# A change to a kernel

A Trainium2 kernel in raw Bass. Each change is traced through the code before it is run; then its result is given, and at the end why.

## The inputs

From the reference program:

~~~python
kernel_name = 'mk_seq_preln_d2_jaxref_r4_9c5523'
~~~

The reference program's inputs, by name, type and shape:

~~~text
L0_attn_x: float32 [16, 512, 256]
L0_attn_Wq: float32 [256, 256]
L0_attn_bq: float32 [256]
L0_attn_Wk: float32 [256, 256]
L0_attn_bk: float32 [256]
L0_attn_Wv: float32 [256, 256]
L0_attn_bv: float32 [256]
L0_attn_Wo: float32 [256, 256]
L0_attn_bo: float32 [256]
L0_ffn_W_r: float32 [256, 256]
L0_ffn_W_k: float32 [256, 256]
L0_ffn_W_v: float32 [256, 256]
L0_ffn_mu_r: float32 [256]
L0_ffn_mu_k: float32 [256]
L1_attn_q_w: float32 [256, 256]
L1_attn_k_w: float32 [256, 256]
L1_attn_v_w: float32 [256, 256]
L1_attn_o_w: float32 [256, 256]
L1_ffn_wf: float32 [256, 256]
L1_ffn_uf: float32 [256, 256]
L1_ffn_bf: float32 [256]
L1_ffn_wi: float32 [256, 256]
L1_ffn_ui: float32 [256, 256]
L1_ffn_bi: float32 [256]
L1_ffn_wc: float32 [256, 256]
L1_ffn_uc: float32 [256, 256]
L1_ffn_bc: float32 [256]
L1_ffn_wo: float32 [256, 256]
L1_ffn_uo: float32 [256, 256]
L1_ffn_bo: float32 [256]
L1_ffn_in_c: float32 [256]
~~~

## The kernel

This version passes the check below.

~~~python
import concourse.bass as bass
from concourse import mybir
from contextlib import ExitStack
TERM = 16
Q_TERMS = (0, 1, 2, 0, 1, 0)
K_TERMS = (0, 0, 0, 1, 1, 2)
ROW_EXTRA = 6 * TERM
ROWS_ALIBI = 6
ROW_MAX = ROW_EXTRA + ROWS_ALIBI
ROWS = ROW_MAX + 2
W_NAMES = ("q0", "k0", "v0", "o0", "fr", "fk", "fv", "q1", "k1", "v1", "o1",
           "wf", "uf", "wi", "ui", "wc", "uc", "wo", "uo")
COL_NAMES = ("bq", "bk", "mu_r", "mu_k", "bf", "bi", "bc", "in_c")
ROW_NAMES = ("bv", "bo", "bo_rnn")
FIRST_WEIGHTS = 3
BEATS = 32
HALF_MAX = 20
LOOP_START = 2
B_TOTAL = 16
DENSE_BANKS = 3
LAST_BUFFERS = 8
def _steps():
    table = [[[] for _ in range(BEATS)] for _ in (0, 1)]
    def put(slot, beat, kind, layer, off, index=0):
        table[slot][beat].append((kind, layer, off, index))
    for slot in (0, 1):
        e_layer, e_off, m_layer, m_off = SLOTS[slot]
        p_layer, p_off, pm_layer, pm_off = SLOTS[1 - slot]
        before = 0 if slot else -1
        put(slot, 2, "back", p_layer, p_off + before, 3)
        for g in range(3):
            put(slot, 8 * g + 11, "back", e_layer, e_off, g)
        put(slot, 0, "maxT", pm_layer, pm_off + before, 1)
        put(slot, HALF_MAX, "maxT", m_layer, m_off, 0)
    put(0, 2, "norm1", 0, 1)
    put(0, 3, "unit1", 0, 1)
    for k in (0, 1):
        put(0, k, "v", 1, -1, k)
        put(0, 3 + k, "onT", 1, -2, k)
        put(0, 5 + k, "proj", 1, -2, k)
        put(0, 6 + k, "nT1", 0, 1, k)
        put(0, 10 + k, "nT4", 1, -2, k)
        put(0, 25 + 2 * k, "zo", 1, -2, k)
    put(0, 6, "norm4", 1, -2)
    put(0, 7, "unit4", 1, -2)
    for k, beat in enumerate((8, 9, 17, 18)):
        put(0, beat, "qk", 0, 1, k)
        put(0, beat + 2, "mid", 0, 1, k)
    for k, beat in enumerate((11, 13, 15, 19, 21, 23)):
        put(0, beat, "gates", 1, -2, k)
        put(0, beat + 1, "gates_end", 1, -2, k)
    put(0, 24, "recur", 1, -2, 0)
    put(0, 25, "recur", 1, -2, 1)
    for k in (0, 1):
        put(1, 3 + k, "onT", 0, 0, k)
        put(1, 5 + k, "proj", 0, 0, k)
        put(1, 8 + 4 * k, "v", 0, 1, k)
        put(1, 10 + k, "nT2", 0, 0, k)
        put(1, 14 + k, "fk", 0, 0, k)
        put(1, 16 + k, "fr", 0, 0, k)
        put(1, 18 + k, "fv", 0, 0, k)
        put(1, 23 + k, "nT3", 0, 0, k)
    put(1, 6, "norm2", 0, 0)
    put(1, 7, "unit2", 0, 0)
    put(1, 12, "mix", 0, 0, 0)
    put(1, 13, "mix", 0, 0, 1)
    put(1, 19, "norm3", 0, 0)
    put(1, 20, "unit3", 0, 0)
    for k in range(4):
        put(1, 25 + k, "qk", 1, 0, k)
        put(1, 27 + k, "mid", 1, 0, k)
    return table
SLOTS = ((0, 0, 1, -1), (1, -1, 0, 1))
BANKED = ("v", "onT", "proj", "nT1", "nT2", "nT3", "nT4", "gates", "zo", "qk", "fk", "fr", "fv", "back", "maxT")
STEPS = _steps()
ORDER = [s for slot in STEPS for beat in slot for s in beat if s[0] in BANKED]
PLACE = {s: n for n, s in enumerate(ORDER)}
assert len(PLACE) == len(ORDER)
IN_TURN = -(-len(ORDER) // DENSE_BANKS) * DENSE_BANKS
ORDER += [None] * (IN_TURN - len(ORDER))
OTHER_EXP = (-2, 1)
OTHER_MAX = (-2, 1)
MAX_COUNTS = (
    (0, 0, 0, 0, 0, 0, 1, 0, 1, 1, 1, 2, 1, 2, 1, 2, 1, 2, 1, 2, 1, 2, 1, 2, 1, 2, 0, 1, 1, 1, 1, 1),
    (1, 1, 1, 1, 1, 2, 1, 0, 0, 1, 1, 2, 0, 0, 1, 2, 2, 2, 1, 0, 0, 1, 0, 1, 1, 2, 2, 2, 1, 1, 1, 0))
assert all(len(c) == BEATS and sum(c) == 32 and sum(c[:HALF_MAX]) >= 16 for c in MAX_COUNTS)
def max_units(slot, beat):
    edge = sum(MAX_COUNTS[slot][:beat])
    units = range(edge, edge + MAX_COUNTS[slot][beat])
    return units[:1], units[1:]
PER_SEQ = dict(x_in=16, res_in=16, bias_added=1, x2_stored=16, x2_in=16, x3_stored=16, zo_stored=16,
               shifted_a=4, shifted=4, square=2, ffn_out=2, keep=1, new=1, state=1)
for _n in "1234":
    PER_SEQ.update({"stats" + _n: 4, "moments" + _n: 4, "eps" + _n: 1, "rstd" + _n: 1, "normed" + _n: 4,
                    f"nT{_n}_full": 2, f"nT{_n}_out": 2})
for _l in "01":
    PER_SEQ.update({k + _l: n for k, n in dict(
        v_full=2, v_out=2, onT_full=2, onT_out=2, proj_full=2, proj_out=2, qk_full=4, qk_high=4, qk_out=4,
        qk_mid=4, qk_low=4, back_full=4, recip=4, back_out=4, maxT_full=2, maxT_out=2, max_high=2, max_low=2,
        av_full=16, av_out=4,
        q_stored=16, k_stored=16, stack_lo=144, stack_hi=144, rows_lo=32, rows_hi=32).items()})
for _l in "01":
    for _b in "ab":
        PER_SEQ.update({k + _b + _l: 32 for k in ("max_full", "max_out", "score_full", "exp_out")})
PER_SEQ.update(gates_full1=6, gates_out1=6, zo_full1=2, zo_out1=2, fk_full0=2, fk_out0=2, fr_full0=2, fr_out0=2,
               fv_full0=2, fv_out0=2)
def freed_by(step):
    kind, layer, _, index = step
    name = kind + "_out" if kind[0] == "n" else f"{kind}_out{layer}"
    signals = [(name, index + 1)]
    if kind == "nT2":
        signals.append(("shifted_a", 2 * index + 2))
    return signals
def sequence_stack_kernel(nc, x, weights, columns, rows, ident_f, ident_b, causal, extra_q, extra_k, out):
    fp32, bf16 = mybir.dt.float32, mybir.dt.bfloat16
    ALU, ACT = mybir.AluOpType, mybir.ActivationFunctionType
    AX_X = mybir.AxisListType.X
    B, S, D = x.shape
    assert B == B_TOTAL
    H, HD = 16, 16
    V_HEAD = HD + 1
    V_ROW = V_HEAD * (H - 1) + 32
    NT = S // 128
    NC = D // 128
    EPS = 1e-5
    SCALE = float(HD) ** -0.5
    parts_dram = [[nc.dram_tensor(f"parts_{n}{layer}", (3, NC * 128, S), bf16, kind="Internal").ap() for n in "qk"]
                  for layer in (0, 1)]
    x2_dram = nc.dram_tensor("x_after_layer0", (B, S, D), fp32, kind="Internal").ap()
    x3_dram = nc.dram_tensor("x_after_attention1", (B, S, D), fp32, kind="Internal").ap()
    zo_dram = nc.dram_tensor("output_gate_input", (B, S, D), fp32, kind="Internal").ap()
    ctx = ExitStack()
    with ctx:
        def sb(name, shape, dt=fp32):
            return ctx.enter_context(nc.sbuf_tensor(name, shape, dt))
        W = sb("W", [128, len(W_NAMES), NC, D])
        col = sb("col", [128, len(COL_NAMES), NC])
        half = sb("half", [128, 2, NC])
        one_minus = sb("one_minus", [128, 2, NC])
        row = sb("row", [128, len(ROW_NAMES), D])
        idf = sb("idf", [128, 128])
        idb = sb("idb", [128, 128], bf16)
        msk = sb("msk", [128, 128], bf16)
        zero_col = sb("zero_col", [128, 1])
        x_sb = sb("x_sb", [128, NT, D])
        xres = [sb("xres0", [128, NT, D]), sb("xres1", [128, NT, D])]
        stat = sb("stat", [128, NT, 6])
        mom = sb("mom", [128, NT, 2])
        var_eps = sb("var_eps", [128, NT])
        minus_half = sb("minus_half", [128, NT])
        rstd = sb("rstd", [128, NT])
        eps = sb("eps", [128, NT])
        credit_cell = sb("credit_cell", [128, 2 + LAST_BUFFERS])
        wait_cell = sb("wait_cell", [128, 2])
        h_sb = sb("h_sb", [128, NT, D])
        on = [sb("on0", [128, NT, D]), sb("on1", [128, NT, D])]
        hT = sb("hT", [128, NC, S + 1])
        hN = sb("hN", [128, NC, S])
        rest = sb("rest", [128, 2, S])
        parts = sb("parts", [128, 2, 3, NC, S], bf16)
        Qs = [sb(f"Qs{n}", [128, H, S], bf16) for n in (0, 1)]
        Ks = [sb(f"Ks{n}", [128, H, S], bf16) for n in (0, 1)]
        V = [sb(f"V{n}", [128, NT, V_ROW]) for n in (0, 1)]
        mx = [sb(f"mx{n}", [128, 2, NT, 8]) for n in (0, 1)]
        mparts = sb("mparts", [128, NT, 2, 8], bf16)
        mT = sb("mT", [16, S], bf16)
        P = sb("P", [128, 2, 4, S])
        oT = sb("oT", [128, S])
        rcp = sb("rcp", [128, NT, 4])
        mix = sb("mix", [128, 2, NC, S])
        act2 = sb("act2", [128, NC, S])
        gate_r = sb("gate_r", [128, NT, D])
        c2 = sb("c2", [128, NC, S])
        SC = ctx.enter_context(nc.psum_tensor("SC", [128, 2, S], fp32))
        MX = ctx.enter_context(nc.psum_tensor("MX", [128, 2, S], fp32))
        AV = ctx.enter_context(nc.psum_tensor("AV", [128, S], fp32))
        DN = ctx.enter_context(nc.psum_tensor("DN", [128, DENSE_BANKS, S], fp32))
        sem = {n: ctx.enter_context(nc.semaphore(n)) for n in PER_SEQ}
        for n in ("consts_in", "weights_in", "state_weights", "memsets", "halves", "state_set", "cu_full", "cu_out",
                  "zsum", "ztanh", "zfinal",
                  *(f"z_{n}{p}" for n in ("in", "stored") for p in range(LAST_BUFFERS))):
            sem[n] = ctx.enter_context(nc.semaphore(n))
        def w(name):
            return W[:, W_NAMES.index(name), :, :]
        def c_(name, c):
            i = COL_NAMES.index(name)
            return col[:, i, c:c + 1]
        credited = ("state", "x3_stored", *(f"z_stored{p}" for p in range(LAST_BUFFERS)))
        class Turn:
            def __init__(self, eng):
                self.eng, self.n, self.i = eng, {}, None
            def done(self, ins, name, by=1):
                self.n[name] = self.n.get(name, 0) + by
                ins.then_inc(sem[name], by)
            def need(self, name, off, n):
                value = self.i * PER_SEQ[name] + (off * PER_SEQ[name] + n + (name in credited))
                if isinstance(value, int):
                    value = min(value, B * PER_SEQ[name] + (name in credited))
                else:
                    assert (LOOP_START + off) * PER_SEQ[name] + n + (name in credited) > 0, name
                if not isinstance(value, int) or value > 0:
                    self.eng.wait_ge(sem[name], value)
            def has(self, off):
                return not isinstance(self.i, int) or 0 <= self.i + off < B
            def steps(self, slot, beat):
                for step in STEPS[slot][beat]:
                    if self.has(step[2]):
                        yield step
            def run(self, body, behind={}):
                for i in range(-1, LOOP_START):
                    self.i = i
                    body()
                    if i in behind:
                        behind[i]()
                self.n = {}
                with self.eng.Fori(LOOP_START, B - 1) as i:
                    self.i = i
                    body()
                for name, n in self.n.items():
                    assert n == PER_SEQ[name], (name, n, PER_SEQ[name])
                for i in (B - 1, B, B + 1):
                    self.i = i
                    body()
        def bank(step):
            return DN[:, PLACE[step] % DENSE_BANKS, :]
        def heads_of_V(layer, k):
            tiles = V[layer][:, 2 * k:2 * k + 2, 0:V_HEAD * H]
            return tiles.rearrange("p t (h d) -> p t h d", d=V_HEAD)[:, :, :, 0:HD]
        def token_tiles(ap):
            return ap.rearrange("p (t d) -> p t d", d=D)
        def dram(ap, i):
            if isinstance(i, int):
                return ap[i].rearrange("(t p) d -> p t d", p=128)
            return ap[bass.ds(i, 1)].rearrange("o (t p) d -> p (o t) d", p=128)
        def gate_in(p):
            return Ks[p // 4][:].rearrange("p h n -> p (h n)").bitcast(fp32)[:, p % 4 * NT * D:(p % 4 + 1) * NT * D]
        def x_last(p):
            return Qs[p // 4][:].rearrange("p h n -> p (h n)").bitcast(fp32)[:, p % 4 * NT * D:(p % 4 + 1) * NT * D]
        block = ctx.enter_context(nc.Block())
        @block.sync
        def _(sp):
            by_feature = weights.rearrange("w (c p) n -> p w c n", p=128)
            for dst, src in ((W[:, 0:FIRST_WEIGHTS], by_feature[:, 0:FIRST_WEIGHTS]),
                             (col[:], columns),
                             (idf[:], ident_f), (idb[:], ident_b), (msk[:], causal),
                             (Qs[0][ROW_EXTRA:ROWS], extra_q[0]), (Qs[1][ROW_EXTRA:ROWS], extra_q[1]),
                             (Ks[0][ROW_EXTRA:ROWS], extra_k), (Ks[1][ROW_EXTRA:ROWS], extra_k)):
                sp.dma_start(dst, src).then_inc(sem["consts_in"], 16)
            for r in range(len(ROW_NAMES)):
                sp.dma_start(row[:, r, :], rows[r:r + 1, :].partition_broadcast(128)).then_inc(sem["consts_in"], 16)
            sp.dma_start(W[:, FIRST_WEIGHTS:], by_feature[:, FIRST_WEIGHTS:]).then_inc(sem["weights_in"], 16)
            t = Turn(sp)
            where = {}
            def at(off):
                return where[off]
            def store_parts(layer, off, sides=(0, 1)):
                for side in sides:
                    t.need(f"qk_low{layer}", off, 2 * side + 2)
                    t.done(sp.dma_start(parts_dram[layer][side].rearrange("t (c p) n -> p t c n", p=128),
                                        parts[:, side]), "qk"[side] + f"_stored{layer}", 16)
            def load_stack(layer, off, hi):
                if hi:
                    for b in "ab":
                        t.need(f"score_full{b}{layer}", off - 1, 32)
                else:
                    t.need(f"q_stored{layer}", off, 16)
                    t.need(f"k_stored{layer}", off, 16)
                heads = slice(8 * hi, 8 * hi + 8)
                for side in (0, 1):
                    src = parts_dram[layer][side]
                    dst = (Qs, Ks)[side][layer]
                    runs = ([(k, p, 1) for k, p in enumerate(K_TERMS)] if side
                            else [(0, 0, 3), (3, 0, 2), (5, 0, 1)])
                    for k, p, m in runs:
                        t.done(sp.dma_start(dst[TERM * k:TERM * (k + m), heads],
                                            src[p:p + m].rearrange("t (d h) n -> (t d) h n", h=H)[:, heads]),
                               ("stack_lo", "stack_hi")[hi] + str(layer), 16)
            def load_max_rows(layer, off, hi):
                t.need(f"maxT_out{layer}", off, hi + 1)
                for part in (0, 1):
                    t.done(sp.dma_start(Qs[layer][ROW_MAX + part:ROW_MAX + part + 1, 8 * hi:8 * hi + 8],
                                        mT[8 * part:8 * part + 8, :]), ("rows_lo", "rows_hi")[hi] + str(layer), 16)
            def load_last(n):
                p = n % LAST_BUFFERS
                sp.dma_start(token_tiles(gate_in(p)), dram(zo_dram, n)).then_inc(sem[f"z_in{p}"], 16)
                sp.dma_start(token_tiles(x_last(p)), dram(x3_dram, n)).then_inc(sem[f"z_in{p}"], 16)
            def first_of_last_pass():
                for b in "ab":
                    for layer in (0, 1):
                        sp.wait_ge(sem[f"score_full{b}{layer}"], 32 * B)
                        sp.wait_ge(sem[f"max_full{b}{layer}"], 32 * B)
                sp.wait_ge(sem["x3_stored"], 16 * LAST_BUFFERS + 1)
                sp.wait_ge(sem["zo_stored"], 16 * LAST_BUFFERS)
                for n in range(LAST_BUFFERS):
                    load_last(n)
            def slot0():
                if t.has(0):
                    load_max_rows(0, 0, 1)
                if t.has(-1):
                    load_stack(1, -1, 1)
                if t.has(0):
                    t.need("x2_stored", -1, 16)
                    t.done(sp.dma_start(xres[0][:], dram(x, at(0))), "res_in", 16)
                if t.has(1):
                    store_parts(0, 1, (0,))
                if t.has(-1):
                    load_max_rows(1, -1, 0)
                if t.has(-2):
                    t.need("proj_out1", -2, 2)
                    t.done(sp.dma_start(dram(x3_dram, at(-2)), xres[1][:]), "x3_stored", 16)
                if t.has(1):
                    store_parts(0, 1, (1,))
                    load_stack(0, 1, 0)
                if t.has(-2):
                    t.need("zo_out1", -2, 2)
                    t.done(sp.dma_start(dram(zo_dram, at(-2)), gate_r[:]), "zo_stored", 16)
            def slot1():
                if t.has(-1):
                    load_max_rows(1, -1, 1)
                if t.has(1):
                    load_stack(0, 1, 1)
                    load_max_rows(0, 1, 0)
                if t.has(-1):
                    t.need("x3_stored", -2, 16)
                    t.done(sp.dma_start(xres[1][:], dram(x2_dram, at(-1))), "x2_in", 16)
                if t.has(0):
                    t.need("normed3", 0, 4)
                    t.done(sp.dma_start(dram(x2_dram, at(0)), xres[0][:]), "x2_stored", 16)
                    store_parts(1, 0)
                    load_stack(1, 0, 0)
            def turn():
                for off in (-2, -1, 0):
                    where[off] = t.i + off if isinstance(t.i, int) else sp.snap(t.i + off)
                if isinstance(t.i, int) and t.i == B + 1:
                    first_of_last_pass()
                slot0()
                slot1()
            t.run(turn)
            sp.wait_ge(sem["x3_stored"], 16 * B + 1)
            sp.wait_ge(sem["zo_stored"], 16 * B)
            for n in range(LAST_BUFFERS, B):
                sp.wait_ge(sem[f"z_stored{n % LAST_BUFFERS}"], 16 * (n // LAST_BUFFERS) + 1)
                load_last(n)
            for p in range(LAST_BUFFERS):
                sp.wait_ge(sem[f"z_stored{p}"], 16 * (B // LAST_BUFFERS) + 1)
        @block.gpsimd
        def _(pool):
            pool.wait_ge(sem["memsets"], N_MEMSETS)
            pool.wait_ge(sem["consts_in"], CONSTS)
            t = Turn(pool)
            def step(kind, layer, off, k):
                if kind[:4] == "norm":
                    n = kind[4]
                    t.need("moments" + n, off, 4)
                    t.done(pool.tensor_tensor(var_eps[:], mom[:, :, 1], eps[:], ALU.add), "eps" + n)
                    t.need("eps" + n, off, 1)
                    t.done(pool.tensor_tensor(rstd[:], var_eps[:], minus_half[:], ALU.pow), "rstd" + n)
                elif kind == "mid":
                    side, c = k // 2, k % 2
                    t.need(f"qk_mid{layer}", off, k + 1)
                    if k == 3:
                        for b in "ab":
                            t.need(f"score_full{b}{layer}", off - 1, 16)
                    t.done(pool.tensor_tensor(parts[:, side, 2, c, :], rest[:, k % 2, :], parts[:, side, 1, c, :],
                                              ALU.subtract), f"qk_low{layer}")
                elif kind == "fk":
                    t.need("fk_out0", off, k + 1)
                    t.done(pool.tensor_tensor(act2[:, k, :], act2[:, k, :], act2[:, k, :], ALU.mult), "square")
            def turn():
                for slot in (0, 1):
                    for beat in range(BEATS):
                        if slot == 0 and beat == 20 and t.has(0):
                            t.need("res_in", 0, 16)
                            for tt in range(NT):
                                ins = pool.tensor_tensor(xres[0][:, tt, :], xres[0][:, tt, :], row[:, 1, :], ALU.add)
                            t.done(ins, "bias_added")
                        for s in t.steps(slot, beat):
                            step(*s)
            t.run(turn)
            pool.wait_ge(sem["cu_out"], 2)
            with pool.Fori(0, B // LAST_BUFFERS) as i:
                for p in range(LAST_BUFFERS):
                    pool.wait_ge(sem[f"z_in{p}"], 32 * i + 32)
                    pool.tensor_tensor(gate_in(p), gate_in(p), h_sb[:].rearrange("p t d -> p (t d)"), ALU.add)\
                        .then_inc(sem["zsum"], 1)
        @block.scalar
        def _(act):
            act.dma_start(x_sb[:], dram(x, 0)).then_inc(sem["x_in"], 16)
            act.wait_ge(sem["memsets"], N_MEMSETS)
            act.wait_ge(sem["consts_in"], CONSTS)
            act.wait_ge(sem["halves"], N_HALVES)
            t = Turn(act)
            def exp_unit(layer, off, u):
                g, kt, pair = u // 8, u // 2 % 4, u % 2
                if u >= 4 and pair == 0:
                    t.need(f"av_full{layer}", off, u // 2 - 1)
                elif pair == 0:
                    t.need(f"av_full{1 - layer}", off + OTHER_EXP[layer], 15 + u // 2)
                n = queries(layer, kt)
                for a in (0, 1):
                    t.need(f"score_full{'ab'[a]}{layer}", off, u + 1)
                    t.done(act.activation(P[:, kt % 2, 2 * pair + a, 0:n], SC[:, a, 0:n], ACT.Exp, scale=SCALE),
                           f"exp_out{'ab'[a]}{layer}")
            def unload(layer, off, g):
                if g:
                    t.need(f"back_full{layer}", off, g)
                else:
                    t.need(f"back_full{1 - layer}", off + OTHER_EXP[layer], 4)
                t.need(f"av_full{layer}", off, 4 * g + 4)
                t.done(act.activation(oT[:], AV[:], ACT.Copy), f"av_out{layer}")
            def step(kind, layer, off, k):
                o = bank((kind, layer, off, k)) if kind in BANKED else None
                both = slice(2 * k, 2 * k + 2)
                if kind in ("onT", "nT1", "nT2", "nT3", "nT4"):
                    tag = str(layer) if kind == "onT" else ""
                    t.need(kind + "_full" + tag, off, k + 1)
                    dst = hN[:, k, :] if kind in ("nT1", "nT3") else hT[:, k, 1:S + 1]
                    t.done(act.activation(dst, o, ACT.Copy), kind + "_out" + tag)
                    if kind == "nT2":
                        for m in (1, 0):
                            t.done(act.activation(mix[:, m, k, :], o, ACT.Copy, scale=c_(("mu_r", "mu_k")[m], k)),
                                   "shifted_a")
                elif kind == "qk":
                    side, c = k // 2, k % 2
                    t.need(f"qk_full{layer}", off, k + 1)
                    bias = c_(("bq", "bk")[side], c) if layer == 0 else zero_col[:]
                    t.done(act.activation(parts[:, side, 0, c, :], o, ACT.Identity, bias=bias), f"qk_high{layer}")
                elif kind == "maxT":
                    t.need(f"maxT_full{layer}", off, k + 1)
                    t.done(act.activation(mT[:], o[0:16, :].bitcast(bf16)[:, 0:S], ACT.Copy), f"maxT_out{layer}")
                elif kind == "v" and layer == 1:
                    t.need("v_full1", off, k + 1)
                    t.done(act.activation(heads_of_V(1, k), o.rearrange("p (t h d) -> p t h d", t=2, d=HD), ACT.Copy),
                           "v_out1")
                elif kind == "mid":
                    t.need(f"qk_out{layer}", off, k + 1)
                    t.done(act.activation(parts[:, k // 2, 1, k % 2, :], rest[:, k % 2, :], ACT.Copy), f"qk_mid{layer}")
                elif kind == "fr":
                    if k == 0:
                        t.need("zo_stored", off - 2, 16)
                    t.need("fr_full0", off, k + 1)
                    t.done(act.activation(gate_r[:, both, :], token_tiles(o), ACT.Tanh, scale=0.5), "fr_out0")
                elif kind == "gates_end":
                    gate, c = k // 2, k % 2
                    o = bank(("gates", layer, off, k))
                    t.need("gates_full1", off, k + 1)
                    dst, bias, scale = ((mix[:, 0, c, :], half[:, 0, c:c + 1], 0.5),
                                        (mix[:, 1, c, :], half[:, 1, c:c + 1], 0.5),
                                        (act2[:, c, :], c_("bc", c), 1.0))[gate]
                    t.done(act.activation(dst, o, ACT.Tanh, bias=bias, scale=scale), "gates_out1")
                elif kind == "zo":
                    t.need("zo_full1", off, k + 1)
                    t.done(act.activation(gate_r[:, both, :], token_tiles(o), ACT.Copy), "zo_out1")
            def turn():
                for slot in (0, 1):
                    e_layer, e_off, _, _ = SLOTS[slot]
                    p_layer, p_off, _, _ = SLOTS[1 - slot]
                    before = 0 if slot else -1
                    if slot == 0 and t.has(0) and t.has(1):
                        t.need("normed1", 0, 4)
                        t.done(act.dma_start(x_sb[:], dram(x, t.i + 1 if isinstance(t.i, int) else act.snap(t.i + 1))),
                               "x_in", 16)
                    for beat in range(BEATS):
                        if t.has(e_off):
                            exp_unit(e_layer, e_off, beat)
                        if beat == 1 and t.has(p_off + before):
                            unload(p_layer, p_off + before, 3)
                        if beat in (9, 17, 25) and t.has(e_off):
                            unload(e_layer, e_off, beat // 8 - 1)
                        for s in t.steps(slot, beat):
                            step(*s)
            t.run(turn)
            with act.Fori(0, B // LAST_BUFFERS) as i:
                numbers = [act.snap(LAST_BUFFERS * i + p) for p in range(LAST_BUFFERS)]
                def store(p):
                    act.wait_ge(sem["zfinal"], LAST_BUFFERS * i + p + 1)
                    act.dma_start(dram(out, numbers[p]), token_tiles(x_last(p))).then_inc(sem[f"z_stored{p}"], 16)
                for p in range(LAST_BUFFERS):
                    act.wait_ge(sem["zsum"], LAST_BUFFERS * i + p + 1)
                    act.activation(gate_in(p), gate_in(p), ACT.Tanh).then_inc(sem["ztanh"], 1)
                    if p:
                        store(p - 1)
                store(LAST_BUFFERS - 1)
        @block.vector
        def _(dve):
            for buf, value in ((hT[:, :, 0:1], 0.0), (zero_col[:], 0.0), (V[0][:], 1.0), (V[1][:], 1.0), (minus_half[:], -0.5), (c2[:], 0.0), (eps[:], EPS)):
                dve.memset(buf, value).then_inc(sem["memsets"], 1)
            for i, n in enumerate(credited[1:]):
                dve.memset(credit_cell[:, i:i + 1], 0.0).then_inc(sem[n], 1)
            dve.wait_ge(sem["memsets"], N_MEMSETS)
            dve.wait_ge(sem["consts_in"], CONSTS)
            i_mu, i_f = COL_NAMES.index("mu_r"), COL_NAMES.index("bf")
            dve.tensor_scalar(one_minus[:], col[:, i_mu:i_mu + 2, :], -1.0, 1.0, ALU.mult, ALU.add).then_inc(sem["halves"], 1)
            dve.tensor_scalar(half[:], col[:, i_f:i_f + 2, :], 0.5, None, ALU.mult).then_inc(sem["halves"], 1)
            for c in range(NC):
                dve.tensor_scalar(c2[:, c, :], c2[:, c, :], c_("in_c", c), 2.0, ALU.add, ALU.mult).then_inc(sem["halves"], 1)
            dve.wait_ge(sem["halves"], N_HALVES)
            dve.memset(credit_cell[:, 1 + LAST_BUFFERS:2 + LAST_BUFFERS], 0.0).then_inc(sem["state"], 1)
            def halve_state_weights():
                dve.wait_ge(sem["weights_in"], 16)
                for name in ("uf", "ui", "uc", "uo"):
                    dve.tensor_scalar(w(name), w(name), 0.5, None, ALU.mult).then_inc(sem["state_weights"], 1)
            t = Turn(dve)
            def stats(n, off, src, tiles):
                for tt in tiles:
                    t.done(dve.bn_stats(stat[:, tt, :], src[:, tt, :]), "stats" + n)
            def moments(n, off):
                t.need("stats" + n, off, 4)
                dve.memset(wait_cell[:, 1:2], 0.0)
                for tt in range(NT):
                    t.done(dve.bn_aggr(mom[:, tt, :], stat[:, tt, :]), "moments" + n)
            def normed(n, off, src):
                t.need("rstd" + n, off, 1)
                for tt in range(NT):
                    t.done(dve.tensor_scalar(h_sb[:, tt, :], src[:, tt, :], mom[:, tt, 0:1], rstd[:, tt:tt + 1],
                                             ALU.subtract, ALU.mult), "normed" + n)
            def max_unit(layer, off, u):
                pair, qt = u // 4, u % 4
                for a in (0, 1):
                    t.need(f"max_full{'ab'[a]}{layer}", off, u + 1)
                    h = 2 * (pair % 4) + a
                    t.done(dve.reduce_max(mx[layer][:, pair // 4, qt, h:h + 1], MX[:, a, 0:keys(layer, qt)], axis=AX_X),
                           f"max_out{'ab'[a]}{layer}")
            def max_parts(layer, off, hi):
                for b in "ab":
                    t.need(f"max_out{b}{layer}", off, 16 * (hi + 1))
                t.done(dve.tensor_scalar(mparts[:, :, 0, :], mx[layer][:, hi], -1.0, None, ALU.mult), f"max_high{layer}")
                t.need(f"max_high{layer}", off, hi + 1)
                t.done(dve.scalar_tensor_tensor(mparts[:, :, 1, :], mx[layer][:, hi], -1.0, mparts[:, :, 0, :],
                                                ALU.mult, ALU.subtract), f"max_low{layer}")
            def step(kind, layer, off, k):
                o = bank((kind, layer, off, k)) if kind in BANKED else None
                both = slice(2 * k, 2 * k + 2)
                if kind == "v" and layer == 0:
                    t.need("v_full0", off, k + 1)
                    for a in (0, 1):
                        ins = dve.tensor_tensor(heads_of_V(0, k)[:, a],
                                                o[:, a * D:(a + 1) * D].rearrange("p (h d) -> p h d", d=HD),
                                                row[:, 0, :].rearrange("p (h d) -> p h d", d=HD), ALU.add)
                    t.done(ins, "v_out0")
                elif kind == "qk":
                    side, c = k // 2, k % 2
                    t.need(f"qk_high{layer}", off, k + 1)
                    if k >= 2:
                        t.need(f"qk_low{layer}", off, k - 1)
                    bias = c_(("bq", "bk")[side], c) if layer == 0 else zero_col[:]
                    t.done(dve.scalar_tensor_tensor(rest[:, k % 2, :], o, bias, parts[:, side, 0, c, :],
                                                    ALU.add, ALU.subtract), f"qk_out{layer}")
                elif kind == "back":
                    t.need(f"back_full{layer}", off, k + 1)
                    if k:
                        t.need(f"back_out{layer}", off, k)
                    else:
                        t.need(f"back_out{1 - layer}", off + OTHER_EXP[layer], 4)
                    back = o.rearrange("p (t h m) -> p t h m", h=4, m=32)
                    t.done(dve.reciprocal(rcp[:], back[:, :, :, HD]), f"recip{layer}")
                    t.need(f"recip{layer}", off, k + 1)
                    t.done(dve.tensor_tensor(
                        on[layer][:, :, 4 * HD * k:4 * HD * (k + 1)].rearrange("p t (h d) -> p t h d", d=HD),
                        back[:, :, :, 0:HD], rcp[:].unsqueeze(3).to_broadcast([128, NT, 4, HD]), ALU.mult),
                        f"back_out{layer}")
                elif kind == "proj":
                    if k == 0:
                        t.need("x2_in", off, 16) if layer else t.need("bias_added", off, 1)
                    t.need(f"proj_full{layer}", off, k + 1)
                    t.done(dve.tensor_tensor(xres[layer][:, both, :], token_tiles(o), xres[layer][:, both, :], ALU.add),
                           f"proj_out{layer}")
                    t.need(f"proj_out{layer}", off, k + 1)
                    stats("24"[layer], off, xres[layer], (2 * k, 2 * k + 1))
                elif kind[:4] == "norm":
                    if kind == "norm1":
                        t.need("x_in", off, 16)
                        stats("1", off, x_sb, range(NT))
                    moments(kind[4], off)
                elif kind[:4] == "unit":
                    normed(kind[4], off, x_sb if kind[4] == "1" else xres[layer])
                elif kind == "mix":
                    t.need("nT2_out", off, 2)
                    t.need("shifted_a", off, 3 + k)
                    m = 1 - k
                    for c in range(NC):
                        t.done(dve.scalar_tensor_tensor(mix[:, m, c, :], hT[:, c, 0:S], one_minus[:, m, c:c + 1],
                                                        mix[:, m, c, :], ALU.mult, ALU.add), "shifted")
                elif kind == "fk":
                    t.need("fk_full0", off, k + 1)
                    t.done(dve.tensor_scalar(act2[:, k, :], o, 0.0, None, ALU.max), "fk_out0")
                elif kind == "fv":
                    t.need("fv_full0", off, k + 1)
                    t.need("fr_out0", off, k + 1)
                    t.done(dve.scalar_tensor_tensor(gate_r[:, both, :], gate_r[:, both, :], 1.0, token_tiles(o),
                                                    ALU.add, ALU.mult), "fv_out0")
                    t.need("fv_out0", off, k + 1)
                    t.done(dve.scalar_tensor_tensor(xres[0][:, both, :], gate_r[:, both, :], 0.5, xres[0][:, both, :],
                                                    ALU.mult, ALU.add), "ffn_out")
                    t.need("ffn_out", off, k + 1)
                    stats("3", off, xres[0], (2 * k, 2 * k + 1))
                elif kind == "recur":
                    if k == 1:
                        t.need("new", off, 1)
                        t.need("keep", off, 1)
                        t.done(dve.scalar_tensor_tensor(c2[:], c2[:], 0.5, act2[:], ALU.mult, ALU.add), "state")
                        return
                    t.need("gates_out1", off, 6)
                    t.done(dve.scalar_tensor_tensor(c2[:], mix[:, 0], 1.0, c2[:], ALU.add, ALU.mult), "keep")
                    t.done(dve.scalar_tensor_tensor(act2[:], mix[:, 1], 1.0, act2[:], ALU.add, ALU.mult), "new")
            def turn():
                for slot in (0, 1):
                    e_layer, e_off, m_layer, m_off = SLOTS[slot]
                    p_layer, p_off, pm_layer, pm_off = SLOTS[1 - slot]
                    before = 0 if slot else -1
                    for beat in range(BEATS):
                        if beat == 0 and t.has(pm_off + before):
                            max_parts(pm_layer, pm_off + before, 1)
                        if beat == HALF_MAX and t.has(m_off):
                            max_parts(m_layer, m_off, 0)
                        first, second = max_units(slot, beat)
                        if t.has(m_off):
                            for u in first:
                                max_unit(m_layer, m_off, u)
                        if beat:
                            for s in t.steps(slot, beat - 1):
                                step(*s)
                        if t.has(m_off):
                            for u in second:
                                max_unit(m_layer, m_off, u)
                    for s in t.steps(slot, BEATS - 1):
                        step(*s)
            t.run(turn, {-1: halve_state_weights})
            for i in range(2):
                dve.wait_ge(sem["cu_full"], i + 1)
                for a in (0, 1):
                    ins = dve.tensor_tensor(h_sb[:, 2 * i + a, :], DN[:, i, a * D:(a + 1) * D], row[:, 2, :], ALU.add)
                ins.then_inc(sem["cu_out"], 1)
            with dve.Fori(0, B // LAST_BUFFERS) as i:
                for p in range(LAST_BUFFERS):
                    dve.wait_ge(sem["ztanh"], LAST_BUFFERS * i + p + 1)
                    dve.tensor_tensor(x_last(p), x_last(p), gate_in(p), ALU.add).then_inc(sem["zfinal"], 1)
        @block.tensor
        def _(pe):
            pe.wait_ge(sem["memsets"], N_MEMSETS)
            pe.wait_ge(sem["consts_in"], CONSTS)
            pe.wait_ge(sem["halves"], N_HALVES)
            t = Turn(pe)
            def take_bank(step):
                n = PLACE[step]
                for back in range(DENSE_BANKS, 2 * IN_TURN, DENSE_BANKS):
                    turns, at = divmod(n - back, IN_TURN)
                    old = ORDER[at]
                    if old is not None and t.has(old[2] + turns):
                        for name, count in freed_by(old):
                            t.need(name, old[2] + turns, count)
                        break
                return bank(step)
            def transposes(o, src, c):
                for tt in range(NT):
                    ins = pe.transpose(o[:, 128 * tt:128 * tt + 128], src[:, tt, 128 * c:128 * c + 128], idf[:])
                return ins
            def features(o, name, c, rhs, start=True, stop=True):
                for kc in range(NC):
                    ins = pe.matmul(o, w(name)[:, kc, 128 * c:128 * c + 128], rhs(kc),
                                    start=start and kc == 0, stop=stop and kc == NC - 1)
                return ins
            def tokens(o, name, i, lhs):
                for a in (0, 1):
                    for kc in range(NC):
                        ins = pe.matmul(o[:, a * D:(a + 1) * D], lhs(kc, slice(128 * (2 * i + a), 128 * (2 * i + a) + 128)),
                                        w(name)[:, kc, :], start=kc == 0, stop=kc == NC - 1)
                return ins
            def hT_all(kc):
                return hT[:, kc, 1:S + 1]
            def hN_all(kc):
                return hN[:, kc, :]
            def hN_tile(kc, tile):
                return hN[:, kc, tile]
            def hT_tile(kc, tile):
                return hT[:, kc, 1 + tile.start:1 + tile.stop]
            def step(kind, layer, off, k):
                L = str(layer)
                if kind == "gates_end":
                    t.need("nT4_out", off, 2)
                    t.done(features(bank(("gates", layer, off, k)), "w" + "fic"[k // 2], k % 2, hT_all, start=False),
                           "gates_full1")
                if kind not in BANKED:
                    return
                o = take_bank((kind, layer, off, k))
                if kind[:2] == "nT":
                    t.need("normed" + kind[2], off, 4)
                    t.done(transposes(o, h_sb, k), kind + "_full")
                elif kind == "onT":
                    t.need("back_out" + L, off, 2 * k + 2)
                    t.done(transposes(o, on[layer], k), "onT_full" + L)
                elif kind == "proj":
                    t.need("onT_out" + L, off, 2)
                    t.done(tokens(o, "o" + L, k, hT_tile), "proj_full" + L)
                elif kind == "qk":
                    t.need(("nT1_out", "nT3_out")[layer], off, 2)
                    t.done(features(o, "qk"[k // 2] + L, k % 2, hN_all), "qk_full" + L)
                elif kind == "v":
                    t.done(tokens(o, "v" + L, k, hN_tile), "v_full" + L)
                elif kind == "fk":
                    t.need("shifted", off, 2)
                    t.done(features(o, "fk", k, lambda kc: mix[:, 1, kc, :]), "fk_full0")
                elif kind == "fr":
                    t.need("shifted", off, 4)
                    t.done(tokens(o, "fr", k, lambda kc, tile: mix[:, 0, kc, tile]), "fr_full0")
                elif kind == "fv":
                    t.need("square", off, 2)
                    t.done(tokens(o, "fv", k, lambda kc, tile: act2[:, kc, tile]), "fv_full0")
                elif kind == "gates":
                    t.need("state", off - 1, 1)
                    features(o, "u" + "fic"[k // 2], k % 2, lambda kc: c2[:, kc, :], stop=False)
                elif kind == "zo":
                    t.done(tokens(o, "wo", k, hT_tile), "zo_full1")
                elif kind == "maxT":
                    t.need("max_low" + L, off, k + 1)
                    for tt in range(NT):
                        ins = pe.transpose(o[0:16, :].bitcast(bf16)[:, 128 * tt:128 * tt + 128],
                                           mparts[:, tt].rearrange("p a h -> p (a h)"), idb[:])
                    t.done(ins, "maxT_full" + L)
                elif kind == "back":
                    t.need("av_out" + L, off, k + 1)
                    for tt in range(NT):
                        ins = pe.transpose(o[:, 128 * tt:128 * tt + 128], oT[:, 128 * tt:128 * tt + 128], idf[:])
                    t.done(ins, "back_full" + L)
            def max_scores(layer, off, u, a):
                pair, qt = u // 4, u % 4
                if u == a == 0:
                    t.need(f"stack_lo{layer}", off, 144)
                if u == 16 and a == 0:
                    t.need(f"stack_hi{layer}", off, 144)
                if u:
                    t.need(f"max_out{'ab'[a]}{layer}", off, u)
                else:
                    t.need(f"max_out{'ab'[a]}{1 - layer}", off + OTHER_MAX[layer], 32)
                n = keys(layer, qt)
                K = ROW_MAX if layer else ROW_EXTRA
                h = 2 * pair + a
                ins = pe.matmul(MX[:, a, 0:n], Qs[layer][0:K, h, 128 * qt:128 * qt + 128], Ks[layer][0:K, h, 0:n],
                                start=True, stop=layer == 0)
                if layer == 1:
                    ins = pe.matmul(MX[:, a, n - 128:n], idb[:], msk[:], start=False, stop=True)
                t.done(ins, f"max_full{'ab'[a]}{layer}")
            def exp_scores(layer, off, u, a):
                g, kt, pair = u // 8, u // 2 % 4, u % 2
                if u in (0, 16) and a == 0:
                    t.need(f"rows_{'hi' if u else 'lo'}{layer}", off, 32)
                if u:
                    t.need(f"exp_out{'ab'[a]}{layer}", off, u)
                else:
                    t.need(f"exp_out{'ab'[a]}{1 - layer}", off + OTHER_EXP[layer], 32)
                n = queries(layer, kt)
                h = 4 * g + 2 * pair + a
                ins = pe.matmul(SC[:, a, 0:n], Ks[layer][0:ROWS, h, 128 * kt:128 * kt + 128],
                                Qs[layer][0:ROWS, h, S - n:S], start=True, stop=layer == 0)
                if layer == 1:
                    ins = pe.matmul(SC[:, a, 0:128], msk[:], idb[:], start=False, stop=True)
                t.done(ins, f"score_full{'ab'[a]}{layer}")
            def with_values(layer, off, m):
                g, kt = m // 4, m % 4
                for b in "ab":
                    t.need(f"exp_out{b}{layer}", off, 2 * m + 2)
                if g and kt == 0:
                    t.need(f"av_out{layer}", off, g)
                elif kt == 0:
                    t.need(f"av_out{1 - layer}", off + OTHER_EXP[layer], 4)
                n = queries(layer, kt)
                for j in range(4):
                    ins = pe.matmul(AV[32 * j:32 * j + 32, S - n:S], V[layer][:, kt, V_HEAD * (4 * g + j):V_HEAD * (4 * g + j) + 32],
                                    P[:, kt % 2, j, 0:n], start=kt == 0, stop=kt == NT - 1)
                t.done(ins, f"av_full{layer}")
            def turn():
                for slot in (0, 1):
                    e_layer, e_off, m_layer, m_off = SLOTS[slot]
                    p_layer, p_off, _, _ = SLOTS[1 - slot]
                    before = 0 if slot else -1
                    for beat in range(BEATS):
                        first, second = max_units(slot, beat)
                        for a in (0, 1):
                            if t.has(e_off):
                                exp_scores(e_layer, e_off, beat, a)
                        if beat == 0 and t.has(p_off + before):
                            with_values(p_layer, p_off + before, 15)
                        if beat and beat % 2 == 0 and t.has(e_off):
                            with_values(e_layer, e_off, beat // 2 - 1)
                        if t.has(m_off):
                            for u in first:
                                for a in (0, 1):
                                    max_scores(m_layer, m_off, u, a)
                        for s in t.steps(slot, beat):
                            step(*s)
                        if t.has(m_off):
                            for u in second:
                                for a in (0, 1):
                                    max_scores(m_layer, m_off, u, a)
            t.run(turn, {-1: lambda: pe.wait_ge(sem["weights_in"], 16),
                         1: lambda: pe.wait_ge(sem["state_weights"], 4)})
            pe.wait_ge(sem["state"], B + 1)
            pe.wait_ge(sem["zo_out1"], 2 * B)
            for i in range(2):
                tokens(DN[:, i, :], "uo", i, lambda kc, tile: c2[:, kc, tile]).then_inc(sem["cu_full"], 1)
N_MEMSETS = 7
N_HALVES = 4
CONSTS = 16 * 12
def queries(layer, kt):
    return 512 - 128 * kt if layer else 512
def keys(layer, qt):
    return 128 * (qt + 1) if layer else 512
def _split(a, dtype):
    import numpy as np
    parts = []
    for _ in range(3):
        p = a.astype(dtype)
        parts.append(p)
        a = a - p.astype(np.float64)
    return parts
def _constants():
    import numpy as np
    bf = mybir.dt.np(mybir.dt.bfloat16)
    H, S = 16, 512
    ratio = 2.0 ** (-8.0 / H)
    slopes = np.array([ratio ** (i + 1) for i in range(H)], np.float32).astype(np.float64)
    line = 4.0 * slopes[:, None] * np.arange(S)[None, :]
    n = ROWS - ROW_EXTRA
    q = np.zeros((2, n, H, S), bf)
    k = np.zeros((n, H, S), bf)
    for i, (kp, qp) in enumerate(zip(_split(line, bf), _split(-line, bf))):
        q[1, i], k[i] = 1.0, kp
        q[1, 3 + i], k[3 + i] = qp, 1.0
    k[ROWS_ALIBI:] = 1.0
    causal = np.where(np.arange(128)[None, :] > np.arange(128)[:, None], -1e30, 0.0).astype(bf)
    return dict(ident_f=np.eye(128, dtype=np.float32), ident_b=np.eye(128).astype(bf), causal=causal,
                extra_q=q, extra_k=k)
def kernel(**inputs):
    import numpy as np
    import concourse.bacc as bacc
    from concourse.bass_utils import run_bass_kernel_spmd
    a = {n: np.asarray(v) for n, v in inputs.items()}
    d_major = np.arange(256).reshape(16, 16).T.reshape(-1)
    weights = np.stack([
        a["L0_attn_Wq"][:, d_major], a["L0_attn_Wk"][:, d_major], a["L0_attn_Wv"], a["L0_attn_Wo"],
        a["L0_ffn_W_r"].T, a["L0_ffn_W_k"].T, a["L0_ffn_W_v"].T,
        a["L1_attn_q_w"][:, d_major], a["L1_attn_k_w"][:, d_major], a["L1_attn_v_w"], a["L1_attn_o_w"],
        a["L1_ffn_wf"].T, a["L1_ffn_uf"].T, a["L1_ffn_wi"].T, a["L1_ffn_ui"].T,
        a["L1_ffn_wc"].T, a["L1_ffn_uc"].T, a["L1_ffn_wo"].T, a["L1_ffn_uo"].T])
    columns = np.stack([a["L0_attn_bq"][d_major], a["L0_attn_bk"][d_major], a["L0_ffn_mu_r"], a["L0_ffn_mu_k"],
                        a["L1_ffn_bf"], a["L1_ffn_bi"], a["L1_ffn_bc"], a["L1_ffn_in_c"]])
    columns = columns.reshape(len(COL_NAMES), 2, 128).transpose(2, 0, 1)
    rows = np.stack([a["L0_attn_bv"], a["L0_attn_bo"], a["L1_ffn_bo"]])
    arrays = dict(x=a["L0_attn_x"], weights=weights, columns=columns, rows=rows, **_constants())
    arrays = {n: np.ascontiguousarray(v) for n, v in arrays.items()}
    nc = bacc.Bacc("TRN2", target_bir_lowering=False, num_devices=1)
    args = [nc.dram_tensor(n, v.shape, mybir.dt.from_np(v.dtype), kind="ExternalInput").ap()
            for n, v in arrays.items()]
    out = nc.dram_tensor("out", arrays["x"].shape, mybir.dt.float32, kind="ExternalOutput").ap()
    sequence_stack_kernel(nc, *args, out)
    result = run_bass_kernel_spmd(nc, [arrays], core_ids=[0])
    return result.results[0]["out"]
~~~

## The check

Each version is built for the chip and then run in the instruction-level simulator with its race detector on. The run must end, and the outputs must be finite and agree with the reference within bounds. A version can fail by a data race, a semaphore race, a deadlock, NaN or inf, wrong values, a read of memory that it has not written, or a refusal by the build. The simulator fills memory that was never written with NaN and refuses most reads of bytes that still belong to an earlier tile.

## Change 1, to the kernel above

~~~diff
--- before.py
+++ after.py
@@ -177,7 +177,7 @@
         DN = ctx.enter_context(nc.psum_tensor("DN", [128, DENSE_BANKS, S], fp32))
         sem = {n: ctx.enter_context(nc.semaphore(n)) for n in PER_SEQ}
         for n in ("consts_in", "weights_in", "state_weights", "memsets", "halves", "state_set", "cu_full", "cu_out",
-                  "zsum", "ztanh", "zfinal",
+                  "zsum0", "zsum1", "ztanh", "zfinal",
                   *(f"z_{n}{p}" for n in ("in", "stored") for p in range(LAST_BUFFERS))):
             sem[n] = ctx.enter_context(nc.semaphore(n))
         def w(name):
@@ -379,10 +379,10 @@
             t.run(turn)
             pool.wait_ge(sem["cu_out"], 2)
             with pool.Fori(0, B // LAST_BUFFERS) as i:
-                for p in range(LAST_BUFFERS):
+                for p in range(0, LAST_BUFFERS, 2):
                     pool.wait_ge(sem[f"z_in{p}"], 32 * i + 32)
                     pool.tensor_tensor(gate_in(p), gate_in(p), h_sb[:].rearrange("p t d -> p (t d)"), ALU.add)\
-                        .then_inc(sem["zsum"], 1)
+                        .then_inc(sem["zsum0"], 1)
         @block.scalar
         def _(act):
             act.dma_start(x_sb[:], dram(x, 0)).then_inc(sem["x_in"], 16)
@@ -476,7 +476,7 @@
                     act.wait_ge(sem["zfinal"], LAST_BUFFERS * i + p + 1)
                     act.dma_start(dram(out, numbers[p]), token_tiles(x_last(p))).then_inc(sem[f"z_stored{p}"], 16)
                 for p in range(LAST_BUFFERS):
-                    act.wait_ge(sem["zsum"], LAST_BUFFERS * i + p + 1)
+                    act.wait_ge(sem[f"zsum{p % 2}"], LAST_BUFFERS // 2 * i + p // 2 + 1)
                     act.activation(gate_in(p), gate_in(p), ACT.Tanh).then_inc(sem["ztanh"], 1)
                     if p:
                         store(p - 1)
@@ -631,10 +631,19 @@
                 for a in (0, 1):
                     ins = dve.tensor_tensor(h_sb[:, 2 * i + a, :], DN[:, i, a * D:(a + 1) * D], row[:, 2, :], ALU.add)
                 ins.then_inc(sem["cu_out"], 1)
+            dve.wait_ge(sem["cu_out"], 2)
             with dve.Fori(0, B // LAST_BUFFERS) as i:
-                for p in range(LAST_BUFFERS):
+                def last_sum(p):
                     dve.wait_ge(sem["ztanh"], LAST_BUFFERS * i + p + 1)
                     dve.tensor_tensor(x_last(p), x_last(p), gate_in(p), ALU.add).then_inc(sem["zfinal"], 1)
+                for p in range(LAST_BUFFERS):
+                    if p % 2:
+                        dve.wait_ge(sem[f"z_in{p}"], 32 * i + 32)
+                        dve.tensor_tensor(gate_in(p), gate_in(p), h_sb[:].rearrange("p t d -> p (t d)"), ALU.add)\
+                            .then_inc(sem["zsum1"], 1)
+                    if p:
+                        last_sum(p - 1)
+                last_sum(LAST_BUFFERS - 1)
         @block.tensor
         def _(pe):
             pe.wait_ge(sem["memsets"], N_MEMSETS)
~~~

### Trace

1. The diff in order.
 - Semaphore list: `zsum` is replaced by `zsum0` and `zsum1`.
 - GpSimd tail: the loop covers only p = 0, 2, 4, 6 and increments `zsum0`. It touches `gate_in(p)`, `h_sb`, `z_in{p}`.
 - Scalar tail: the wait becomes `zsum{p % 2}` at `LAST_BUFFERS // 2 * i + p // 2 + 1`.
 - Vector tail: a new `wait_ge(sem["cu_out"], 2)`; odd p sums now run here and increment `zsum1`; `last_sum(p - 1)` is delayed by one place.

2. Names and space. The only users of the old `zsum` are the GpSimd increment and the Scalar wait, and both are rewritten. `sem[...]` is created for both new names. Semaphore total: `PER_SEQ` holds 14 + 28 + 52 + 16 + 10 = 120, the extra list holds 8 + 4 + 16 = 28, so 148 against 256 in the hardware. No tensor grows.

3. Count check for `zsum0`. Pool increments once per even p, so after trip i = 0 the values run 1, 2, 3, 4 for p = 0, 2, 4, 6. Scalar waits 4·0 + p // 2 + 1 = 1, 2, 3, 4. In trip i = 1, the last (B // LAST_BUFFERS = 2), Pool reaches 5 to 8 and Scalar waits 4 + 1 to 4 + 4. The numbers agree. There is no middle trip.

4. Count check for `zsum1`. Vector increments for p = 1, 3, 5, 7, giving 1 to 4 and then 5 to 8. Scalar waits p // 2 + 1 = 1, 2, 3, 4, then 5 to 8. Each semaphore has one incrementing engine. Could a later p's increment satisfy an earlier p's wait out of order? Vector is strict FIFO, so value k means the k-th odd sum is complete. The old single `zsum` shared by two engines would have been ambiguous; the split removes that.

5. Does Vector read its own `h_sb` too early? The writes are `dve.tensor_tensor(h_sb[:, 2 * i + a, :], ...)` for i = 0, 1 and a = 0, 1, with `ins.then_inc(sem["cu_out"], 1)` on the a = 1 instruction only. Same-engine program order is not enough: the VectorE page of the Trainium skill measures stale same-engine reads without a semaphore. Here the added `dve.wait_ge(sem["cu_out"], 2)` stands before the loop. The value 2 arrives after the last of the four writes, and the three earlier ones precede it on the FIFO engine. `cu_out` has exactly two increments in all, both from here, and Pool's own wait on 2 is unaffected.

6. Does the Vector sum read `gate_in(p)` before the load lands? The load side is `load_last(n)`: two DMAs on `z_in{p}`, each worth 16, into `gate_in(p)` and `x_last(p)`. Vector waits `32 * i + 32`: 32 in trip 0 and 64 in trip 1. The DMA page warns that two DMAs in flight on one semaphore make intermediate values ambiguous. 32 is the full total of the two, and the third and fourth DMAs are issued only after `z_stored{p}` reaches 17, so no intermediate value is used.

7. Is the trip 1 load into `gate_in(1)` ordered after every trip 0 access? The chain: Vector sum(1), `zsum1` = 1, Scalar tanh, `ztanh` = 2, Vector `last_sum(1)` reads `gate_in(1)` and writes `x_last(1)`, `zfinal` = 2, Scalar store, `z_stored1` = 1 + 16 = 17, SP `wait_ge(..., 16 * 1 + 1)`, load n = 9. Each link is an explicit wait. Vector's wait on `z_in1` at 32 also lies before the increments to 64, so that semaphore is ordered as well.

8. Is Vector's delayed schedule a deadlock? Trip 0 on Vector: sum 1, last_sum 0, last_sum 1, sum 3, last_sum 2, last_sum 3, sum 5, last_sum 4, last_sum 5, sum 7, last_sum 6, last_sum 7. On Scalar: tanh 0, tanh 1, store 0, tanh 2, store 1, tanh 3, store 2, and so on.
 - tanh 0 needs Pool only. tanh 1 needs sum 1, which needs only `z_in1`.
 - store 0 needs `zfinal` 1, from last_sum 0, which needs `ztanh` 1: met.
 - tanh 2 needs Pool's second sum. store 1 needs last_sum 1, which needs `ztanh` 2: met before store 0.
 - tanh 3 needs sum 3, which sits behind last_sum 1, already free.
 - store 2 needs last_sum 2, needing `ztanh` 3, posted by tanh 2. The pattern repeats to p = 7, where store(7) needs last_sum 7 and `ztanh` 8, both free.

9. The trip boundary is the sharper question: in trip 1 Vector blocks on `z_in1` = 64 before it does last_sum 0. That needs load 9, hence store 1 of trip 0. SP issues n = 8 first, waiting for `z_stored0` = 17. Both stores come from trip 0 work alone, and Vector has finished last_sum 7 of trip 0 by then. Later, sum 7 of trip 1 needs load 15, hence store 7 of trip 0, which Scalar issues before its trip 1. No cycle.

10. `last_sum` thresholds: `ztanh` 8i + p + 1. Scalar still runs tanh in ascending p, so the count identifies p. `zfinal` is incremented in order 0 to 7, matching `LAST_BUFFERS * i + p + 1` in `store`. The helper closes over `i` inside the loop and is called there only, so it holds the loop register expression.

11. Other overlaps. Pool and Vector now run together: Pool writes even slots, Vector writes odd slots; `gate_in(p)` starts at `p % 4 * NT * D` = 0, 1024, 2048, 3072 fp32 of a 4096-element view (16·512 bf16 = 16 KiB), so the slots are disjoint. Both only read `h_sb`, and nothing writes it after `cu_out` = 2.

12. Operand legality. The Vector add has three fp32 SBUF operands of [128, 1024]; `h_sb` rearranged is 4·256 = 1024. All start at partition 0, so the quadrant hang described for VectorE does not apply. Contention for the shared port with Pool only costs time. Values: the same addition is done on another engine, with no duplicate and no missing p.

13. Earlier contents of `Ks`. PE reads end before the loads, since `first_of_last_pass` waits `score_full` and `max_full` at 32·B. Vector touches the region only after `z_in{p}`, so it inherits that order.

14. Weighing. No fault was found in counts, ordering, liveness or operands. The riskiest new access is Vector's read of its own freshly written `h_sb`, closed by `dve.wait_ge(sem["cu_out"], 2)`; next is trip 1's early wait on `z_in1`, closed by the stores of trip 0. The forecast is that the version passes.

Verdict before the run: it passes the check (chance of passing: 96 in 100).

### Result

The version passed the check.

## Why change 1 passed

A near version failed with a data race:

~~~text
RaceCondition: Single-core race (core 0)
READ(h_sb) without proper synchronization with prior op WRITE(h_sb) which is DVE instruction #3754, but this READ is only synchronized with DVE instructions through #3753.
Prior Instruction I-4723 : DVE TensorTensor wait:S[cu_full]>=1 out=[dt.float32@h_sb_set:[[1024, 128], [1, 256]]] in=[dt.float32@DN_set:[[1536, 128], [1, 256]], dt.float32@row_set+512:[[768, 128], [1, 256]]] op=AluOpType.add 
[cut]
~~~

From that version to this one:

~~~diff
--- before.py
+++ after.py
@@ -632,4 +632,5 @@
                     ins = dve.tensor_tensor(h_sb[:, 2 * i + a, :], DN[:, i, a * D:(a + 1) * D], row[:, 2, :], ALU.add)
                 ins.then_inc(sem["cu_out"], 1)
+            dve.wait_ge(sem["cu_out"], 2)
             with dve.Fori(0, B // LAST_BUFFERS) as i:
                 def last_sum(p):
~~~

The risk is the move of the odd sums to Vector. In the original kernel only Pool read `h_sb` in the tail, behind `pool.wait_ge(sem["cu_out"], 2)`. Now Vector reads it in `dve.tensor_tensor(gate_in(p), gate_in(p), h_sb[:]...` soon after its own four writes. Issue order on the engine does not make those writes visible: the VectorE page of the Trainium skill records stale same-engine reads on trn2 without a semaphore, and the checker enforces the same.

The line that keeps it right is the added `dve.wait_ge(sem["cu_out"], 2)`. `cu_out` receives one increment per i, each attached to the a = 1 write, so 2 means the last of the four in-order writes is complete.

The near version lacks exactly that line. Its message names a write to `h_sb` by a DVE TensorTensor with `wait:S[cu_full]>=1`, 256 columns from `DN` and `row_set+512`. That matches i = 0, a = 0. It says the read is synchronized only through DVE instruction #3753 while the write is #3754. The reading instruction is cut off; likely it is Vector's first odd sum, p = 1.

The rest holds by counting: `zsum0` and `zsum1` each have one incrementing engine, and each reaches 8.

The trace in hindsight. Step 5 decided it: it asked whether Vector reads its own `h_sb` too early and closed that with the added wait, the line the near version lacks. Recounted: 148 semaphores, four waits per trip on each of `zsum0` and `zsum1`, 17 on `z_stored1` before load 9, and 4096 fp32 per view with four 1024-element slots all agree with the code. The pass settles the liveness doubts of steps 8 and 9 in the simulator; a chip run is not run.

To carry over. When a read of a buffer is moved from another engine onto the Vector engine that wrote it, check that a wait that covers the last write, or an explicit drain, stands before the read, because program order on that engine does not cover it.
